# A change to a kernel

A Trainium2 kernel in raw Bass. Each change is traced through the code before it is run; then its result is given, and at the end why.

## The inputs

From the reference program:

~~~python
kernel_name = 'mk_seq_preln_d4_jaxref_r8_87b3b8'
~~~

The reference program's inputs, by name, type and shape:

~~~text
L0_attn_x: float32 [1, 2048, 128]
L0_attn_Wq: float32 [128, 128]
L0_attn_bq: float32 [128]
L0_attn_Wk: float32 [128, 128]
L0_attn_bk: float32 [128]
L0_attn_Wv: float32 [128, 128]
L0_attn_bv: float32 [128]
L0_attn_Wo: float32 [128, 128]
L0_attn_bo: float32 [128]
L0_ffn_W1: float32 [512, 128]
L0_ffn_W2: float32 [128, 512]
L0_ffn_ln_g: float32 [128]
L0_ffn_ln_b: float32 [128]
L0_ffn_router_W: float32 [64, 128]
L0_ffn_router_b: float32 [64]
L0_ffn_raw_U: float32 [64, 128]
L0_ffn_raw_V: float32 [64, 128]
L0_ffn_gamma: float32 [1, 1, 128]
L1_attn_Wq: float32 [128, 128]
L1_attn_bq: float32 [128]
L1_attn_Wk: float32 [128, 128]
L1_attn_bk: float32 [128]
L1_attn_Wv: float32 [128, 128]
L1_attn_bv: float32 [128]
L1_attn_Wo: float32 [128, 128]
L1_attn_bo: float32 [128]
L1_ffn_w1: float32 [128, 512]
L1_ffn_b1: float32 [512]
L1_ffn_w2: float32 [512, 128]
L1_ffn_b2: float32 [128]
L2_attn_Wq: float32 [128, 1024]
L2_attn_Wk: float32 [128, 256]
L2_attn_Wv: float32 [128, 256]
L2_attn_Wo: float32 [1024, 128]
L2_ffn_gate_w: float32 [128, 8]
L2_ffn_w1: float32 [8, 128, 512]
L2_ffn_b1: float32 [8, 512]
L2_ffn_w2: float32 [8, 512, 128]
L2_ffn_b2: float32 [8, 128]
L2_ffn_gamma: float32 [128]
L2_ffn_beta: float32 [128]
L3_attn_w_att_val: float32 [16, 8, 8]
L3_attn_wv_w: float32 [128, 128]
L3_attn_wv_b: float32 [128]
L3_attn_out_w: float32 [128, 128]
L3_attn_out_b: float32 [128]
L3_ffn_norm_scale: float32 [128]
L3_ffn_gate_w: float32 [128, 8]
L3_ffn_gate_b: float32 [8]
L3_ffn_mlp1_w: float32 [8, 128, 512]
L3_ffn_mlp1_b: float32 [8, 512]
L3_ffn_mlp2_w: float32 [8, 256, 128]
L3_ffn_mlp2_b: float32 [8, 128]
~~~

## The kernel

This version passes the check below. Parts that the changes do not touch are left out, as marked.

~~~python
from contextlib import ExitStack
import numpy as np
import concourse.bass as bass
from concourse import mybir
ALU = mybir.AluOpType
ACT = mybir.ActivationFunctionType
AX = mybir.AxisListType
F32 = mybir.dt.float32
F16 = mybir.dt.float16
P = 128
S = 2048
H = 16
CW = 512
CH = S // CW
TT = S // P
# ... lines 16 to 285 left out
def narrow_attention(nc, psum, name, xn, x, ident16, q_all, k_all, v_ext, q_dram, k_dram, wv, wo, bo, bv,
                     inv_dram):
    G = H // 4
    UNITS = G * CH
    STEPS = UNITS * TT
    LEAD = 4
    OFF = TT + LEAD
    PV_LAG = 2
    SLOTS = 3
# ... lines 295 to 299 left out
    with ExitStack() as ctx:
# ... lines 301 to 309 left out
        probs = sb("probs", [P, SLOTS * 4, CW])
# ... lines 311 to 341 left out
        for s in range(STEPS + 1):
            p = s + OFF
            if s < STEPS:
# ... lines 345 to 347 left out
            if s < STEPS and s > G * TT and s % (G * TT) in Y_STEPS:
# ... lines 349 to 412 left out
        def _(pe):
# ... lines 414 to 439 left out
            def pv(s, half):
                g, c, kt = unit_of(s)
                if half == 0:
                    pe.wait_ge(ring_taken, entry["score", s, J_ORDER[3]] + 1)
                    if kt == 0:
                        after(pe, o_copied, s // TT)
                at = slice(half * CW // 2, (half + 1) * CW // 2)
                for j in range(4):
                    mm = nc.tensor.matmul(psum[32 * j:32 * j + 32, O_BANK, at], v_ext[:, kt, 4 * g + j, :],
                                          probs[:, 4 * (s % SLOTS) + j, at], start=kt == 0 and half == 0,
                                          stop=kt == TT - 1 and half == 1)
                if half == 1:
                    mm.then_inc(pv_done, 1)
# ... lines 453 to 466 left out
            for p in range(STEPS + OFF + PV_LAG):
# ... lines 468 to 472 left out
                if p < STEPS:
# ... lines 474 to 478 left out
                if 0 <= s < STEPS:
# ... lines 480 to 483 left out
                if s >= PV_LAG:
                    pv(s - PV_LAG, 0)
                if p < STEPS:
                    max_pair(p, 2)
                if 0 <= s < STEPS:
                    score(s, 0)
                    score(s, 1)
                if s >= PV_LAG:
                    pv(s - PV_LAG, 1)
                if p % TT == 1 and 1 <= p // TT <= UNITS:
                    turn(p // TT - 1)
                if G * TT < s < STEPS and s % (G * TT) in Y_STEPS:
# ... lines 496 to 499 left out
        def _(act):
# ... lines 501 to 513 left out
            def copy_out(u):
                g, c, kt = unit_of(u * TT)
                act.wait_ge(pv_done, (u + 1) * TT)
                nc.scalar.copy(o_sb[:, c % 2, g, :], psum[:, O_BANK, :]).then_inc(o_copied, 1)
# ... lines 518 to 523 left out
            for s in range(STEPS + PV_LAG):
                if s < STEPS:
                    for j in J_ORDER:
                        act.wait_ge(ring_ready, entry["score", s, j] + 1)
                        if j == J_ORDER[0]:
                            after(act, pv_done, s - SLOTS + 1)
                        nc.scalar.activation(probs[:, 4 * (s % SLOTS) + j, :], psum[:, bank(("score", s, j)), :],
# ... lines 531 to 534 left out
                if G * TT < s < STEPS and s % (G * TT) in Y_STEPS:
                    add_bias(s // (G * TT) - 1, Y_STEPS.index(s % (G * TT)))
                if s >= PV_LAG and (s - PV_LAG) % TT == TT - 1:
                    copy_out((s - PV_LAG) // TT)
# ... lines 539 to 541 left out
        def _(dve):
# ... lines 543 to 564 left out
            for p in range(STEPS):
# ... lines 566 to 646 left out
                    sp.dma_start(part[other, g, :], part[own, g, :]).then_inc(twin_in, 16)
            sp.wait_ge(twin_in, 16 * 4 * KJ)
        @block.tensor
        def _(pe):
            pe.wait_ge(w_in, 16 * len(loads))
            pe.wait_ge(squares_ready, 1)
            for first in range(0, J, 4):
                last = min(first + 4, J)
                mm = nc.tensor.matmul(psum[:, first // 4, 0:(last - first) * P], mean_w[:, :],
                                      squares[:, first:last, :], start=True, stop=True)
            mm.then_inc(norms_ready, 1)
            pe.wait_ge(weights_ready, 4)
            for t, (n, c) in enumerate(tiles):
                after(pe, turned_done, t - 1)
                x_c = xn[:, c * CW:(c + 1) * CW]
                nc.tensor.matmul(psum[:, t % 2, :], w[:, n, :], x_c, start=True, stop=True)
                nc.tensor.matmul(psum[:, 2 + t % 2, :], w_turned[:, n, :], x_c, start=True,
                                 stop=True).then_inc(proj_ready, 1)
        @block.scalar
        def _(act):
            act.wait_ge(w_in, 16 * len(loads))
            nc.scalar.activation(squares[:, :, :], w[:, :, :], ACT.Square).then_inc(squares_ready, 1)
            act.wait_ge(step, 2)
            nc.scalar.activation(bound[:, :], bound[:, :], ACT.Sqrt, scale=2.0 * P * P).then_inc(root_ready, 1)
            for t in range(len(tiles)):
                act.wait_ge(value_ready, t + 1)
                for rows, dst in places(t, q_hi, k_hi):
                    nc.scalar.copy(dst, value[rows, t % R, :]).then_inc(high_ready, 1)
        @block.vector
        def _(dve):
            done = [0]
            def link(ins):
                done[0] += 1
                ins.then_inc(step, 1)
                dve.wait_ge(step, done[0])
            dve.wait_ge(norms_ready, 1)
            nc.vector.reduce_max(bound[:, 0:1], psum[:, 0:2, :], AX.XY).then_inc(step, 1)
            nc.vector.reduce_max(bound[:, 1:2], psum[:, 2, 0:KJ * P], AX.X).then_inc(step, 1)
            done[0] = 2
            dve.wait_ge(root_ready, 1)
            link(nc.vector.tensor_scalar(inverse[:, :], bound[:, :], 1e-15, None, ALU.max))
            link(nc.vector.reciprocal(power[:, :], inverse[:, :]))
            link(nc.vector.tensor_scalar(unit[:, :].bitcast(mybir.dt.uint32), power[:, :].bitcast(mybir.dt.uint32),
                                         0x7F800000, None, ALU.bitwise_and))
            link(nc.vector.tensor_scalar(factor[:, :], unit[:, :], QK_BOUND, None, ALU.mult))
            link(nc.vector.tensor_tensor(both[:, :], factor[:, 0:1], factor[:, 1:2], ALU.mult))
            link(nc.vector.reciprocal(exp_scale[:, :], both[:, :]))
            link(nc.vector.tensor_scalar(exp_scale[:, :], exp_scale[:, :], 0.125, None, ALU.mult))
            for t in (w, w_turned):
                for k, at in ((0, slice(0, QJ)), (1, slice(QJ, J))):
                    nc.vector.tensor_scalar(t[:, at, :], t[:, at, :], factor[:, k:k + 1], None,
                                            ALU.mult).then_inc(weights_ready, 1)
            dve.wait_ge(tables_in, 32)
            def turn(t):
                at = slice(tiles[t][1] * CW, (tiles[t][1] + 1) * CW)
                dve.wait_ge(proj_ready, t + 1)
                after(dve, value_ready, t - R + 1)
                nc.vector.tensor_tensor(by_cos[:, t % R, :], psum[:, t % 2, :], cos[:, at], ALU.mult)
                nc.vector.tensor_tensor(by_sin[:, t % R, :], psum[:, 2 + t % 2, :], sin[:, at],
                                        ALU.mult).then_inc(turned_done, 1)
            def low(t):
                for k, ((rows, high), (rows, dst)) in enumerate(zip(places(t, q_hi, k_hi), places(t, q_lo, k_lo))):
                    dve.wait_ge(high_ready, parts_through(t) + k + 1)
                    nc.vector.tensor_tensor(dst, value[rows, t % R, :], high, ALU.subtract).then_inc(low_ready, 1)
            for t in range(len(tiles)):
                turn(t)
                if t >= LOW_LAG:
                    low(t - LOW_LAG)
            for t in range(len(tiles) - LOW_LAG, len(tiles)):
                low(t)
        @block.gpsimd
        def _(pool):
            for t in range(len(tiles)):
                pool.wait_ge(turned_done, t + 1)
                after(pool, low_ready, parts_through(t - R + 1))
                nc.gpsimd.tensor_tensor(value[:, t % R, :], by_cos[:, t % R, :], by_sin[:, t % R, :],
                                        ALU.add).then_inc(value_ready, 1)
def wide_attention(nc, psum, name, xn, x, ident16, q_hi, q_lo, k_hi, k_lo, exp_scale, wv, wo, inv_dram):
    G = H // 4
    UNITS = G * CH
    STEPS = UNITS * TT
# ... lines 728 to 734 stand in the diff
    J_ORDER = (0, 1, 3, 2)
    SUM_STEP, INVERT_STEP, SCALE_STEP, Y_STEP = 2, 5, 7, 9
    with ExitStack() as ctx:
        def sb(n, shape, dt=F32):
            return ctx.enter_context(nc.sbuf_tensor(f"{name}_{n}", shape, dt))
        sem = stage_semaphores(nc, ctx, name)
        w_v = sb("w_v", [P, 2 * P])
        w_o = sb("w_o", [P, 2 * G, P])
        v_all = sb("v_all", [P, TT, 2 * P])
        probs = sb("probs", [P, SLOTS * 4, CW])
        row_unit = sb("row_unit", [P, P], F16)
        ones = sb("ones", [P, 32])
        tile_max = sb("tile_max", [P, 2, 4, 4, CH])
        neg_max = sb("neg_max", [P, 16])
        max_parts = sb("max_parts", [P, 32], F16)
        max_rows = sb("max_rows", [32, 2, P], F16)
        m_rows = sb("m_rows", [P, 2, CW], F16)
        sums = sb("sums", [P, 4, CW])
        sum_sb = sb("sum_sb", [P, CW])
        sums_t = sb("sums_t", [P, 16])
        inverse = sb("inverse", [P, 16])
        inverse_all = sb("inverse_all", [P, 2, CW])
        o_sb = sb("o_sb", [P, 2, CW])
        y_sb = sb("y_sb", [P, CW])
        w_in = sem("w_in")
        consts_set = sem("consts_set")
        ring_ready = sem("ring_ready")
        ring_taken = sem("ring_taken")
        max_ready = sem("max_ready")
        max_taken = sem("max_taken")
        neg_step = sem("neg_step")
        parts_ready = sem("parts_ready")
        rows_in = sem("rows_in")
        pv_done = sem("pv_done")
        dve_added = sem("dve_added")
        pool_added = sem("pool_added")
        o_copied = sem("o_copied")
        sums_in = sem("sums_in")
        inverse_ready = sem("inverse_ready")
        inverse_out = sem("inverse_out")
        inverse_in = sem("inverse_in")
        scaled = sem("scaled")
        x_ready = sem("x_ready")
        order = [("v", t, 0) for t in range(TT)] + [("turn", 0, 0)]
        for s in range(STEPS):
            p = s + OFF
            order += [("score", s, j) for j in J_ORDER]
            if p % TT == 1 and 2 <= p // TT <= UNITS:
                order.append(("turn", p // TT - 1, 0))
            if s % TT == SUM_STEP and s > TT:
                order.append(("sum", s // TT - 1, 0))
            if s % TT == Y_STEP and s > TT:
                order.append(("y", s // TT - 1, 0))
        order += [("sum", UNITS - 1, 0), ("y", UNITS - 1, 0)]
        entry = {key: n for n, key in enumerate(order)}
        def bank(key):
            return S_BANK + entry[key] % S_BANKS
        def unit_of(s):
            u = s // TT
            return u % G, u // G, s % TT
        def adds_through(s):
            return 2 * (s // TT * (TT - 1) + s % TT) if s >= 0 else 0
        block = ctx.enter_context(nc.Block())
        @block.sync
        def _(sp):
            sp.dma_start(w_v[:, :], wv).then_inc(w_in, 16)
            sp.dma_start(w_o[:, :, :], wo).then_inc(w_in, 16)
            def put_rows(u):
                sp.wait_ge(ring_taken, entry["turn", u, 0] + 1)
                for part in range(2):
                    sp.dma_start(m_rows[part:P:32, u % 2, :],
                                 max_rows[part * 16:part * 16 + 16, u % 2, :]).then_inc(rows_in, 16)
            def put_sums(u):
                sp.wait_ge(ring_taken, entry["sum", u, 0] + 1)
                after(sp, inverse_ready, u)
                sp.dma_start(sums_t[:, :], sum_sb[0:P:32, :]).then_inc(sums_in, 16)
            def put_inverse(u):
                sp.wait_ge(inverse_ready, u + 1)
                sp.dma_start(inv_dram[u].rearrange("j (a t) -> (j a) t", t=16), inverse[:, :]).then_inc(inverse_out, 16)
                sp.wait_ge(inverse_out, 16 * (u + 1))
                after(sp, scaled, 2 * u)
                for j in range(4):
                    sp.dma_start(inverse_all[64 * (j % 2):64 * (j % 2) + 64, j // 2, :],
                                 inv_dram[u, j, :].partition_broadcast(64)).then_inc(inverse_in, 16)
            put_rows(0)
# ... lines 820 to 825 left out
        def _(pe):
            PRODUCTS = ((q_hi, k_hi), (q_lo, k_hi), (q_hi, k_lo))
            def max_pair(p, j0):
                g, c, i = unit_of(p)
                qt, kc = i // CH, i % CH
                for t in (0, 1):
                    after(pe, max_taken, 4 * p + j0 + t - M_BANKS + 1)
                for k, (q, key) in enumerate(PRODUCTS):
                    for t in (0, 1):
                        j = J_ORDER[j0 + t]
                        rows = slice(64 * (j % 2), 64 * (j % 2) + 64)
                        mm = nc.tensor.matmul(psum[:, (4 * p + j0 + t) % M_BANKS, :],
                                              q[rows, 2 * g + j // 2, c * CW + qt * P:c * CW + qt * P + P],
                                              key[rows, g, kc * CW:kc * CW + CW], start=k == 0, stop=k == 2)
                        if k == 2:
                            mm.then_inc(max_ready, 1)
            def claim(key):
                after(pe, ring_taken, entry[key] - S_BANKS + 1)
            def score_pair(s, j0):
                g, c, kt = unit_of(s)
                for j in J_ORDER[j0:j0 + 2]:
                    claim(("score", s, j))
                for k, (q, key) in enumerate(PRODUCTS):
                    for j in J_ORDER[j0:j0 + 2]:
                        rows = slice(64 * (j % 2), 64 * (j % 2) + 64)
                        nc.tensor.matmul(psum[:, bank(("score", s, j)), :], key[rows, g, kt * P:kt * P + P],
                                         q[rows, 2 * g + j // 2, c * CW:c * CW + CW], start=k == 0, stop=False)
                for j in J_ORDER[j0:j0 + 2]:
                    rows = slice(32 * j, 32 * j + 2)
                    nc.tensor.matmul(psum[:, bank(("score", s, j)), :], row_unit[rows, :], m_rows[rows, s // TT % 2, :],
                                     start=False, stop=True).then_inc(ring_ready, 1)
            def turn(u):
                pe.wait_ge(parts_ready, u + 1)
                claim(("turn", u, 0))
                nc.tensor.transpose(psum[0:32, bank(("turn", u, 0)), 0:P // 2].bitcast(F16), max_parts[:, :],
                                    ident16[:, :]).then_inc(ring_ready, 1)
            def pv(s):
                g, c, kt = unit_of(s)
                pe.wait_ge(ring_taken, entry["score", s, J_ORDER[3]] + 1)
                if kt == 0:
                    after(pe, o_copied, 2 * (s // TT))
                for j in range(4):
                    at = 64 * (j % 2)
                    mm = nc.tensor.matmul(psum[at:at + 64, O_BANK + j // 2, :], v_all[:, kt, 64 * g:64 * g + 64],
                                          probs[:, 4 * (s % SLOTS) + j, :], start=kt == 0, stop=kt == TT - 1)
                mm.then_inc(pv_done, 1)
            def sum_up(u):
                pe.wait_ge(dve_added, adds_through(u * TT + TT - 1))
                pe.wait_ge(pool_added, adds_through(u * TT + TT - 1))
                claim(("sum", u, 0))
                for j in range(4):
                    mm = nc.tensor.matmul(psum[32 * j:32 * j + 32, bank(("sum", u, 0)), :], ones[:, :], sums[:, j, :],
                                          start=True, stop=True)
                mm.then_inc(ring_ready, 1)
            def y(u):
                g = u % G
                pe.wait_ge(scaled, 2 * (u + 1))
                claim(("y", u, 0))
                for b in range(2):
                    mm = nc.tensor.matmul(psum[:, bank(("y", u, 0)), :], w_o[:, 2 * g + b, :], o_sb[:, b, :],
                                          start=b == 0, stop=b == 1)
                mm.then_inc(ring_ready, 1)
            pe.wait_ge(consts_set, 2)
            for p in range(STEPS + OFF + PV_LAG):
                s = p - OFF
                if p < STEPS:
                    max_pair(p, 0)
                if p < TT:
                    if p == 0:
                        pe.wait_ge(w_in, 32)
                    claim(("v", p, 0))
                    nc.tensor.matmul(psum[:, bank(("v", p, 0)), 0:2 * P], xn[:, p * P:(p + 1) * P], w_v[:, :],
                                     start=True, stop=True).then_inc(ring_ready, 1)
                if 0 <= s < STEPS:
                    if s % TT == 0:
                        pe.wait_ge(rows_in, 32 * (s // TT + 1))
                    score_pair(s, 0)
                if p < STEPS:
                    max_pair(p, 2)
                if 0 <= s < STEPS:
# ... lines 906 to 917 stand in the diff
        def _(act):
            def copy_rows(u):
                act.wait_ge(ring_ready, entry["turn", u, 0] + 1)
                after(act, rows_in, 32 * (u - 1))
                nc.scalar.copy(max_rows[:, u % 2, :],
                               psum[0:32, bank(("turn", u, 0)), 0:P // 2].bitcast(F16)).then_inc(ring_taken, 1)
            def copy_sums(u):
                act.wait_ge(ring_ready, entry["sum", u, 0] + 1)
                after(act, sums_in, 16 * u)
                nc.scalar.copy(sum_sb[:, :], psum[:, bank(("sum", u, 0)), :]).then_inc(ring_taken, 1)
            def copy_y(u):
                act.wait_ge(ring_ready, entry["y", u, 0] + 1)
                after(act, x_ready, u)
                nc.scalar.copy(y_sb[:, :], psum[:, bank(("y", u, 0)), :]).then_inc(ring_taken, 1)
            def copy_out(u):
                act.wait_ge(pv_done, (u + 1) * TT)
                for b in range(2):
                    nc.scalar.copy(o_sb[:, b, :], psum[:, O_BANK + b, :]).then_inc(o_copied, 1)
            for t in range(TT):
# ... lines 937 to 943 stand in the diff
                        if j == J_ORDER[0] and s >= SLOTS:
                            old = s - SLOTS
                            act.wait_ge(pv_done, old + 1)
                            last = old + 1 if old % TT == 0 else old
                            act.wait_ge(dve_added, adds_through(last))
                            act.wait_ge(pool_added, adds_through(last))
                        nc.scalar.activation(probs[:, 4 * (s % SLOTS) + j, :], psum[:, bank(("score", s, j)), :],
                                             ACT.Exp, scale=exp_scale).then_inc(ring_taken, 1)
                p = s + OFF
                if p % TT == 1 and 2 <= p // TT <= UNITS:
                    copy_rows(p // TT - 1)
                if TT < s < STEPS and s % TT == SUM_STEP:
# ... lines 956 to 963 stand in the diff
            u, kt = s // TT, s % TT
            if kt == 0:
                return
            if kt == 1 and u:
                eng.wait_ge(ring_ready, entry["sum", u - 1, 0] + 1)
            eng.wait_ge(ring_taken, entry["score", s, j] + 1)
            if kt > 1:
                eng.wait_ge(added, adds_through(s - 1) - 1 + j % 2)
            before = probs[:, 4 * ((s - 1) % SLOTS) + j, :] if kt == 1 else sums[:, j, :]
            engine.tensor_tensor(sums[:, j, :], before, probs[:, 4 * (s % SLOTS) + j, :], ALU.add).then_inc(added, 1)
        @block.vector
        def _(dve):
            def take_max(p, t):
                i = p % TT
                j, n = J_ORDER[t], 4 * p + t
                dve.wait_ge(max_ready, n + 1)
                nc.vector.tensor_reduce(tile_max[:, (p // TT) % 2, j, i // CH, i % CH:i % CH + 1],
                                        psum[:, n % M_BANKS, :], AX.X, ALU.max).then_inc(max_taken, 1)
            def split_max(u):
                dve.wait_ge(max_taken, 4 * TT * (u + 1))
                nc.vector.tensor_reduce(neg_max[:, :], tile_max[:, u % 2, :, :, :].rearrange("p j q c -> p (j q) c"),
                                        AX.X, ALU.max, negate=True).then_inc(neg_step, 1)
                dve.wait_ge(neg_step, 2 * u + 1)
                if u:
                    dve.wait_ge(ring_ready, entry["turn", u - 1, 0] + 1)
                nc.vector.tensor_scalar(max_parts[:, 0:16], neg_max[:, :], 1.0 / MAX_UNIT, None,
                                        ALU.mult).then_inc(neg_step, 1)
                dve.wait_ge(neg_step, 2 * u + 2)
                nc.vector.scalar_tensor_tensor(max_parts[:, 16:32], neg_max[:, :], 1.0 / MAX_UNIT,
                                               max_parts[:, 0:16], ALU.mult, ALU.subtract).then_inc(parts_ready, 1)
            def invert(u):
                dve.wait_ge(sums_in, 16 * (u + 1))
                after(dve, inverse_out, 16 * u)
                nc.vector.reciprocal(inverse[:, :], sums_t[:, :]).then_inc(inverse_ready, 1)
            for p in range(STEPS + OFF + 1):
                s = p - OFF
                if p < STEPS:
                    for t in range(4):
                        take_max(p, t)
                    if p % TT == TT - 1:
                        split_max(p // TT)
                if 1 <= s <= STEPS:
                    for j in (0, 1):
                        add_up(dve, nc.vector, s - 1, j, dve_added)
                if TT < s < STEPS and s % TT == INVERT_STEP:
                    invert(s // TT - 1)
            invert(UNITS - 1)
        @block.gpsimd
        def _(pool):
            def scale_out(u):
                pool.wait_ge(inverse_in, 64 * (u + 1))
                pool.wait_ge(o_copied, 2 * (u + 1))
                for b in range(2):
                    nc.gpsimd.tensor_tensor(o_sb[:, b, :], o_sb[:, b, :], inverse_all[:, b, :],
                                            ALU.mult).then_inc(scaled, 1)
            def add_y(u):
                pool.wait_ge(ring_taken, entry["y", u, 0] + 1)
                at = slice(u // G * CW, (u // G + 1) * CW)
                after(pool, x_ready, u)
                nc.gpsimd.tensor_tensor(x[:, at], x[:, at], y_sb[:, :], ALU.add).then_inc(x_ready, 1)
            nc.gpsimd.memset(row_unit[:, :], MAX_UNIT).then_inc(consts_set, 1)
            nc.gpsimd.memset(ones[:, :], 1.0).then_inc(consts_set, 1)
            for s in range(STEPS):
                for j in (2, 3):
                    add_up(pool, nc.gpsimd, s, j, pool_added)
                if s > TT and s % TT == SCALE_STEP:
                    scale_out(s // TT - 1)
                if s > TT and s % TT == Y_STEP + 1:
                    add_y(s // TT - 1)
            scale_out(UNITS - 1)
            add_y(UNITS - 1)
def mlp(nc, psum, name, xn, w1_dram, b1_dram, w2_dram, b2_dram, x):
    HB = 4
    with ExitStack() as ctx:
        def sb(n, shape, dt=F32):
            return ctx.enter_context(nc.sbuf_tensor(f"{name}_{n}", shape, dt))
        sem = stage_semaphores(nc, ctx, name)
        w1 = sb("w1", [P, HB * P])
        w2 = sb("w2", [P, HB, P])
        b1 = sb("b1", [P, HB])
# ... lines 1044 to 1667 left out
~~~

## The check

Each version is built for the chip and then run in the instruction-level simulator with its race detector on. The run must end, and the outputs must be finite and agree with the reference within bounds. A version can fail by a data race, a semaphore race, a deadlock, NaN or inf, wrong values, a read of memory that it has not written, or a refusal by the build. The simulator fills memory that was never written with NaN and refuses most reads of bytes that still belong to an earlier tile.

## Change 1, to the kernel above

~~~diff
--- before.py
+++ after.py
@@ -728,7 +728,7 @@
     LEAD = 3
     OFF = TT + LEAD
     PV_LAG = 2
-    SLOTS = 3
+    SLOTS = 4
     M_BANKS = 3
     S_BANK, S_BANKS = 3, 3
     O_BANK = 6
@@ -906,12 +906,15 @@
                     score_pair(s, 2)
                 if p % TT == 1 and 1 <= p // TT <= UNITS:
                     turn(p // TT - 1)
-                if s >= PV_LAG:
+                if s >= PV_LAG and s % 2 == 0:
+                    if s > PV_LAG:
+                        pv(s - PV_LAG - 1)
                     pv(s - PV_LAG)
                 if TT < s < STEPS and s % TT == SUM_STEP:
                     sum_up(s // TT - 1)
                 if TT < s < STEPS and s % TT == Y_STEP:
                     y(s // TT - 1)
+            pv(STEPS - 1)
             sum_up(UNITS - 1)
             y(UNITS - 1)
         @block.scalar
@@ -937,7 +940,7 @@
                 act.wait_ge(ring_ready, entry["v", t, 0] + 1)
                 nc.scalar.copy(v_all[:, t, :], psum[:, bank(("v", t, 0)), 0:2 * P]).then_inc(ring_taken, 1)
             copy_rows(0)
-            for s in range(STEPS + PV_LAG):
+            for s in range(STEPS + PV_LAG + 1):
                 if s < STEPS:
                     for j in J_ORDER:
                         act.wait_ge(ring_ready, entry["score", s, j] + 1)
@@ -956,8 +959,8 @@
                     copy_sums(s // TT - 1)
                 if TT < s < STEPS and s % TT == Y_STEP:
                     copy_y(s // TT - 1)
-                if s >= PV_LAG and (s - PV_LAG) % TT == TT - 1:
-                    copy_out((s - PV_LAG) // TT)
+                if s > PV_LAG and s % TT == PV_LAG:
+                    copy_out(s // TT - 1)
             copy_sums(UNITS - 1)
             copy_y(UNITS - 1)
         def add_up(eng, engine, s, j, added):
~~~

### Trace

1. The diff, hunk by hunk.
- Hunk 1: `SLOTS` goes 3 to 4 in `wide_attention`. It sizes `probs` and sets the slot index `s % SLOTS` used by exp, pv and `add_up`, plus the reuse distance `old = s - SLOTS`.
- Hunk 2: PE issues pv only on even s, in pairs `pv(s - 3)`, `pv(s - 2)`, with a tail `pv(STEPS - 1)`. It touches PSUM banks 6 and 7, `v_all`, `probs`, `pv_done`, and waits on `ring_taken` and `o_copied`.
- Hunk 3: the ACT loop runs one step longer, to `STEPS + PV_LAG + 1`.
- Hunk 4: `copy_out` moves from `(s - PV_LAG) % TT == TT - 1` to `s % TT == PV_LAG`. It touches `o_sb`, banks 6 and 7, `pv_done`, `o_copied`.

2. Constants. TT = 16, CH = 4, G = 4, UNITS = 16, STEPS = 256, OFF = 19. `probs` grows from 12·512·4 = 24576 to 16·512·4 = 32768 bytes per partition. The stage's own tensors come to 1024 + 4096 + 16384 + 32768 + 256 + 128 + 512 + 64 + 64 + 512 + 2048 + 8192 + 2048 + 64 + 64 + 4096 + 4096 + 2048 = 78464 bytes. The dtypes and sizes of q_hi, q_lo, k_hi, k_lo, x and xn are allocated in left-out lines, so no full total can be formed; the growth is 8 KiB.

3. Does every pv run exactly once? s = 2: `s > PV_LAG` is false, so pv(0). s = 4: pv(1), pv(2). s = 18: pv(15), pv(16). s = 256: pv(253), pv(254). s = 257 is odd and adds nothing; the tail is pv(255). All 256 run, ascending, so `pv_done` still counts in step order. The set is complete.

4. Slot reuse. At ACT step s ≥ 4 the exp waits `pv_done >= old + 1` with old = s - 4. For even s, pv(s-4) is issued in PE step s-2. For odd s, pv(s-4) is the first of the pair in PE step s-1. Both precede what PE issues after step s's scores, so this wait needs nothing later on PE. Example: s = 17, old = 13, and pv(13) is in PE step 16.
The adders: `last = old + 1 if old % TT == 0 else old`. The kt == 1 add reads slots of steps 16u and 16u+1, so reuse of slot 16u waits for adds through 16u+1. `before` also indexes by `% SLOTS`. For old = 0 the exp at s = 4 waits for adds_through(1) = 2 on each adder. Reuse is ordered by `act.wait_ge(dve_added, adds_through(last))` and its pool twin.

5. Can the pairing stall before a unit boundary? pv(1) and pv(2) in PE step 4 need `ring_taken` through exps of step 2. ACT reaches those with scores of step 2, already issued. Ring claims reach back three entries: while PE issues scores of step 4, it needs takes from earlier entries, which ACT's exps supply. No knot appears through s = 17.

6. Now the first boundary, s = 18, on PE. After `score_pair(18, 0)` and `score_pair(18, 2)`: p = 37, p % 16 = 5, so no turn. Then `s % 2 == 0` gives pv(15), then pv(16). For pv(16), kt = 0, so `after(pe, o_copied, 2 * (s // TT))` asks for o_copied at 2. The body of `after` is left out; its uses with counts of 0 or below show a wait that is skipped at such counts, and here the count is positive. Only after pv(16) does PE reach `sum_up(s // TT - 1)`, that is sum_up(0), since SUM_STEP = 2 and 16 < 18 < 256.

7. Who raises o_copied? Only `copy_out`, twice per call. In ACT's loop the new condition is `s > PV_LAG and s % TT == PV_LAG`. s = 2 fails the first half; s = 18 is the first call, copy_out(0). Before the change it was s = 17, where (17 - 2) % 16 = 15.

8. What precedes copy_out(0) in ACT step 18? The exps of step 18, whose scores are issued. `copy_rows` needs p % 16 = 1, and 37 does not give it. Then `if TT < s < STEPS and s % TT == SUM_STEP: copy_sums(s // TT - 1)` runs, standing above the new copy_out line. copy_sums(0) begins with `act.wait_ge(ring_ready, entry["sum", u, 0] + 1)`.

9. Could ring_ready reach that count without sum_up(0)? Entries before it: 16 v plus turn 0 make 17; scores for s = 0..18 make 76; turn 1 falls at p = 33, s = 14, one more. The y of a unit needs s > TT with s % 16 = 9, so none yet. The total is 94, so entry["sum",0,0] = 94 and the wait asks for 95. PE has issued exactly 94 ring_ready increments by then: 17 + 76 + 1. The 95th is sum_up(0)'s `mm.then_inc(ring_ready, 1)`.

10. The cycle. PE stands at pv(16) waiting for o_copied = 2. That count comes from copy_out(0), which sits behind copy_sums(0) in ACT's stream. copy_sums(0) waits for ring_ready = 95, which comes from sum_up(0), behind pv(16) in PE's stream. Each sequencer takes its program in order; the Trainium skill's TensorE page permits only pulling LDWEIGHTS ahead of matmuls, and has MATMULs start and complete in program order. Such a pull does not issue a later matmul past a semaphore wait.

11. Does another engine break it? DVE and Pool raise `dve_added`, `pool_added`, `max_taken`, `scaled`, but never o_copied or ring_ready. scale_out(0) itself waits for o_copied = 2. No relief.

12. Tail, briefly. At ACT s = 258, 258 % 16 = 2, so copy_out(15) is reached by the enlarged range and needs pv_done = 256, supplied by the tail pv(255). sum_up(15) follows pv(255) on PE and copy_sums(15) comes after the loop, so that end has no cycle. It is never reached.

13. Weighing. Slot reuse and coverage hold. The space total is open but its growth is modest, and nothing printed refuses the build. The PE/ACT cycle at s = 18 holds on every schedule, with pv_done reaching 16 and then no progress. The forecast is a deadlock in the first wide attention stage.

Verdict before the run: it deadlocks (chance of passing: 3 in 100).

### Result

The version deadlocked.

~~~text
DeadlockException: Deadlock detected!
simulate(): machine quiescent with 24 timeline(s) still parked — deadlock:
  Core 0: ACT waits for PE, PE waits for ACT.
  The program has branches, so an instruction said to be still to come may never run.
  Core 0: ACT is stuck at I-33514 (TensorCopy, kernel.py:930): att2_ring_ready (Sem104) is 94 and must be >= 95. PE I-23615 (Matmult, kernel.py:877) would add 1, but comes 8 instructions after I-23605, where PE is stuck; 993 more instructions would add to it.
  Core 0: PE is stuck at I-23605 (Matmult, kernel.py:869): att2_o_copied (Sem114) is 0 and must be >= 2. ACT I-33516 (TensorCopy, kernel.py:938) would add 1, but comes 1 i
~~~

## Trying a fix

Step 10 found it: ACT I-33514 is `copy_sums(0)` with `att2_ring_ready` 94 of 95, and PE I-23605 is `pv(16)` with `att2_o_copied` 0 of 2. The message is cut after ACT I-33516. Hoisting `copy_out` above `copy_sums` needs only `pv(15)` and keeps the paired order.

~~~diff
--- before.py
+++ after.py
@@ -956,10 +956,10 @@
                 if p % TT == 1 and 2 <= p // TT <= UNITS:
                     copy_rows(p // TT - 1)
+                if s > PV_LAG and s % TT == PV_LAG:
+                    copy_out(s // TT - 1)
                 if TT < s < STEPS and s % TT == SUM_STEP:
                     copy_sums(s // TT - 1)
                 if TT < s < STEPS and s % TT == Y_STEP:
                     copy_y(s // TT - 1)
-                if s > PV_LAG and s % TT == PV_LAG:
-                    copy_out(s // TT - 1)
             copy_sums(UNITS - 1)
             copy_y(UNITS - 1)
~~~

At s = 18, `pv(15)` brings `pv_done` to 16, `copy_out(0)` brings `o_copied` to 2, and `pv(16)`, `sum_up(0)` and `copy_sums(0)` follow. Ring order is unchanged, because `copy_out` takes no ring entry. Rewriting `o_sb` stays behind `copy_y` of the previous unit. Exp at s = 20 needs `pv_done` 17, already reachable. The build reached simulation, so space should hold. The remaining risk is a race hidden by the deadlock, which looks small. Chance of passing: 94 in 100.

The patched version passed the check.

The run confirms that the deadlock is gone and that outputs, races and build pass, though the patched version was not run on a chip. The patch cures the fault by reordering ACT's waits, and adds none. The pairs and four slots stay; the copy of the sums now stands behind both output copies. Placing `sum_up` above the pv pair on PE would also break the cycle by the code (not run).

## Why change 1 failed

The deciding rule comes from the code: each engine's stream takes its waits in order. Before the change, `pv(15)` and `copy_out(0)` both fell at s = 17, ahead of both sum calls. On a chip both sequencers would wait for ever, and the Trainium skill's page on debugging hangs lists unsatisfiable semaphore waits as a cause (chip not run).

The trace in hindsight. The forecast was right, by the right cause. Steps 6 to 10 decided it, and they hold; the patched version passed with only the ACT half of that order changed. Recounted, turn 1 does fall at s = 14, the tensors add to 78464 bytes, and the 256 pv calls are complete.

Step 6 rested on the left-out body of `after`; the message shows that it does wait for o_copied to reach 2. Step 2 left the space total open; the program was built and simulated, so space was not the obstacle.

To carry over. When a matmul group is delayed or paired across a unit boundary, list for both engines the order of every wait in that loop step, and check that the copy freeing its accumulator is not queued behind a wait on something the matmul engine issues later.
